# Rescheduling of the attention rows, mean subtraction and weight centring, plus a reworked FFN residual split and a finer-grained final output stage

A Trainium2 kernel in raw Bass for eight cores, reviewed for correctness before it was run.

## The reference

~~~python
import numpy as np
import jax
import jax.numpy as jnp
def _softmax(x, axis=-1):
    return jax.nn.softmax(x, axis=axis)
def _gelu(x):
    return jax.nn.gelu(x, approximate=True)
def _silu(x):
    return jax.nn.silu(x)
def _sigmoid(x):
    return jax.nn.sigmoid(x)
def _layernorm(x, axis=-1, eps=1e-5):
    m = jnp.mean(x, axis=axis, keepdims=True)
    v = jnp.var(x, axis=axis, keepdims=True)
    return (x - m) / jnp.sqrt(v + eps)
def _scatter_add(tgt, idx, src, axis=0):
    return tgt.at[idx].add(src)
def _segment_sum(src, seg, n):
    return jax.ops.segment_sum(src, seg, n)
kernel_name = 'mk_seq_postln_d1_jaxref_1024_00b8c5'
def setup_inputs(seed: int = 0):
    np.random.seed(seed)
    _w = jnp.asarray
    def _L0_attn_setup():
        import jax, jax.numpy as jnp
        import numpy as np
        import math
        E = 1024
        B, T = (8, 2048)
        key = jax.random.key(seed)
        ks = jax.random.split(key, 7)
        s = 1.0 / math.sqrt(E)
        return {'X': jax.random.normal(ks[0], (B, T, E), dtype=jnp.float32), 'Wq': jax.random.uniform(ks[1], (E, E), jnp.float32, -s, s), 'bq': jax.random.uniform(ks[2], (E,), jnp.float32, -s, s), 'Wk': jax.random.uniform(ks[3], (E, E), jnp.float32, -s, s), 'bk': jax.random.uniform(ks[4], (E,), jnp.float32, -s, s), 'Wv': jax.random.uniform(ks[5], (E, E), jnp.float32, -s, s), 'bv': jax.random.uniform(ks[6], (E,), jnp.float32, -s, s)}
    _L0_attn_in = _L0_attn_setup()
    def _L0_ffn_setup():
        import jax, jax.numpy as jnp
        import numpy as np
        GROUP = 16
        EPS = 1e-05
        def _dequant(q, scale):
            w = q.astype(jnp.float32) / 7.5 - 1.0
            return w * jnp.repeat(scale, GROUP, axis=1)
        def _qlora_linear(x, q, scale, bias, la, lb):
            w = _dequant(q, scale)
            base = jnp.einsum('btd,od->bto', x, w) + bias
            lora = jnp.einsum('btr,or->bto', jnp.einsum('btd,rd->btr', x, la), lb)
            return base + lora
        def _layernorm(x, g, b):
            mu = jnp.mean(x, axis=-1, keepdims=True)
            var = jnp.mean(jnp.square(x - mu), axis=-1, keepdims=True)
            return (x - mu) * jax.lax.rsqrt(var + EPS) * g + b
        key = jax.random.key(seed)
        ks = jax.random.split(key, 6)
        D, R, B, T = (1024, 32, 8, 4096)
        x = jax.random.normal(ks[0], (B, T, D), dtype=jnp.float32)
        qweights = jax.random.randint(ks[1], (6, D, D), 0, 16, dtype=jnp.int32)
        scales = jax.random.uniform(ks[2], (6, D, D // GROUP), dtype=jnp.float32)
        biases = jax.random.normal(ks[3], (6, D), dtype=jnp.float32) * 0.02
        lora_a = jax.random.normal(ks[4], (6, R, D), dtype=jnp.float32) * 0.02
        lora_b = jax.random.normal(ks[5], (6, D, R), dtype=jnp.float32) * 0.02
        ln_gamma = jnp.ones((3, D), dtype=jnp.float32)
        ln_beta = jnp.zeros((3, D), dtype=jnp.float32)
        return {'x': x, 'qweights': qweights, 'scales': scales, 'biases': biases, 'lora_a': lora_a, 'lora_b': lora_b, 'ln_gamma': ln_gamma, 'ln_beta': ln_beta}
    _L0_ffn_in = _L0_ffn_setup()
    _d = {
        "L0_attn_X": _L0_attn_in["X"],
        "L0_attn_Wq": _L0_attn_in["Wq"],
        "L0_attn_bq": _L0_attn_in["bq"],
        "L0_attn_Wk": _L0_attn_in["Wk"],
        "L0_attn_bk": _L0_attn_in["bk"],
        "L0_attn_Wv": _L0_attn_in["Wv"],
        "L0_attn_bv": _L0_attn_in["bv"],
        "L0_ffn_qweights": _L0_ffn_in["qweights"],
        "L0_ffn_scales": _L0_ffn_in["scales"],
        "L0_ffn_biases": _L0_ffn_in["biases"],
        "L0_ffn_lora_a": _L0_ffn_in["lora_a"],
        "L0_ffn_lora_b": _L0_ffn_in["lora_b"],
        "L0_ffn_ln_gamma": _L0_ffn_in["ln_gamma"],
        "L0_ffn_ln_beta": _L0_ffn_in["ln_beta"],
    }
    _x0 = _d["L0_attn_X"]
    _d["L0_attn_X"] = jax.random.normal(jax.random.fold_in(jax.random.key(seed), 1), (16, 2048, 1024), dtype=_x0.dtype)
    del _x0
    return _d
def reference(L0_attn_X, L0_attn_Wq, L0_attn_bq, L0_attn_Wk, L0_attn_bk, L0_attn_Wv, L0_attn_bv, L0_ffn_qweights, L0_ffn_scales, L0_ffn_biases, L0_ffn_lora_a, L0_ffn_lora_b, L0_ffn_ln_gamma, L0_ffn_ln_beta):
    def _L0_attn_ref(X, Wq, bq, Wk, bk, Wv, bv):
        import jax, jax.numpy as jnp
        import numpy as np
        import math
        E = 1024
        B, T = (8, 2048)
        q = jnp.einsum('bte,fe->btf', X, Wq) + bq
        k = jnp.einsum('bte,fe->btf', X, Wk) + bk
        v = jnp.einsum('bte,fe->btf', X, Wv) + bv
        scores = jnp.einsum('bie,bje->bij', q, k) / math.sqrt(E)
        i = jnp.arange(scores.shape[-2])[:, None]
        j = jnp.arange(scores.shape[-1])[None, :]
        scores = jnp.where(j > i, -jnp.inf, scores)
        attn = jax.nn.softmax(scores, axis=-2)
        return jnp.einsum('bij,bje->bie', attn, v)
    def _L0_ffn_ref(x, qweights, scales, biases, lora_a, lora_b, ln_gamma, ln_beta):
        import jax, jax.numpy as jnp
        import numpy as np
        GROUP = 16
        EPS = 1e-05
        def _dequant(q, scale):
            w = q.astype(jnp.float32) / 7.5 - 1.0
            return w * jnp.repeat(scale, GROUP, axis=1)
        def _qlora_linear(x, q, scale, bias, la, lb):
            w = _dequant(q, scale)
            base = jnp.einsum('btd,od->bto', x, w) + bias
            lora = jnp.einsum('btr,or->bto', jnp.einsum('btd,rd->btr', x, la), lb)
            return base + lora
        def _layernorm(x, g, b):
            mu = jnp.mean(x, axis=-1, keepdims=True)
            var = jnp.mean(jnp.square(x - mu), axis=-1, keepdims=True)
            return (x - mu) * jax.lax.rsqrt(var + EPS) * g + b
        h = x
        for blk in range(3):
            i0, i1 = (2 * blk, 2 * blk + 1)
            y = _qlora_linear(h, qweights[i0], scales[i0], biases[i0], lora_a[i0], lora_b[i0])
            y = _layernorm(y, ln_gamma[blk], ln_beta[blk])
            y = jax.nn.gelu(y, approximate=False)
            y = _qlora_linear(y, qweights[i1], scales[i1], biases[i1], lora_a[i1], lora_b[i1])
            h = y + h
        return h
    x = L0_attn_X
    x = _layernorm(x + _L0_attn_ref(x, L0_attn_Wq, L0_attn_bq, L0_attn_Wk, L0_attn_bk, L0_attn_Wv, L0_attn_bv), axis=-1)
    x = _layernorm(x + _L0_ffn_ref(x, L0_ffn_qweights, L0_ffn_scales, L0_ffn_biases, L0_ffn_lora_a, L0_ffn_lora_b, L0_ffn_ln_gamma, L0_ffn_ln_beta), axis=-1)
    return x
~~~

## The kernel before

This version passed the check below.

Parts that the change does not touch are left out, as marked.

~~~python
import numpy as np
import ml_dtypes
from contextlib import ExitStack
import concourse.bass as bass
import concourse.mybir as mybir
from concourse.bass_utils import run_bass_kernel_spmd
F32 = mybir.dt.float32
BF16 = mybir.dt.bfloat16
I32 = mybir.dt.int32
AF = mybir.ActivationFunctionType
ALU = mybir.AluOpType
AX = mybir.AxisListType
E = 1024
T = 2048
NSEQ = 2
EC = 8
TT = 512
EPS = 1e-5
NEG = -1.0e30
NBLK = 3
A_XT = 0
A_R0 = 8192
A_H = 10240
A_V = 18432
A_P2 = 26624
A_WV = 28928
A_BT = 33024
A_R = 37120
A_DQ = 43264
A_DO = 47360
A_BVC = 48384
A_MU = 49408
A_RS = 49920
A_SQ = 50432
A_LORA = 50944
POOL_N = 51968
F_H = (A_DQ, 2048, A_H, A_V)
F_HB = (0, 6144, A_H + 4096, A_V + 4096)
F_Y = (A_DO, A_R0, A_H + 6144, A_V + 6144)
F_W = (A_BT, A_WV)
F_RS = (A_P2, A_P2 + 512, A_LORA, A_LORA + 512)
F_SQ = A_P2 + 1024
F_XR = A_R
F_OUT = (A_R + 2048, A_R + 3072, A_R + 4096, A_R + 5120)
C_BQ, C_BK, C_FB, C_GAM, C_BET, C_ONE = 0, 8, 16, 64, 88, 112
C_N = 240
S_EPS = 0
S_U = 8
S_W = 16
S_FBC = 24
S_T = 72
S_CJ = 144
S_ROW = 160
S_DQ = 352
S_FIN = 360
S_N = 440
class Queue:
# ... lines 58 to 62 left out
    def _waits(self, after):
# ... lines 64 to 71 left out
        return todo
    def put(self, fn, *after, sig=True):
        todo = self._waits(after)
        if not sig:
# ... lines 76 to 79 left out
        return (self.sem, self.n)
    def dma(self, slot, out, in_, *after):
        todo = self._waits(after)
        slot.n += 16
        self.items.append((todo, lambda e: e.dma_start(out=out, in_=in_), slot.sem, 16))
        return (slot.sem, slot.n)
    def emit(self, e, last):
        for todo, fn, sem, by in self.items:
            for s, v in todo:
# ... lines 89 to 98 left out
def build_program():
    nc = bass.Bass("TRN2", target_bir_lowering=False)
    din = lambda n, s, d: nc.dram_tensor(n, s, d, kind="ExternalInput").ap()
# ... lines 102 to 112 left out
    out_h = nc.dram_tensor("out", [NSEQ, T, E], F32, kind="ExternalOutput").ap()
    x1s = nc.dram_tensor("x1s", [NSEQ, 4, 128, EC * TT], F32)
    weffs = nc.dram_tensor("weffs", [6, EC, 128, E], BF16)
    with ExitStack() as ctx:
        sbt = lambda n, s, d: ctx.enter_context(nc.sbuf_tensor(n, s, d))
        POOLT = sbt("POOLT", [128, POOL_N], F32)
        CF = sbt("CF", [128, C_N], F32)
        CB = sbt("CB", [128, 384], BF16)
        SM = sbt("SM", [128, S_N], F32)
        HL = sbt("HL", [128, 48], BF16)
        ps = [ctx.enter_context(nc.psum_tensor(f"ps{i}", [128, 512], F32))
# ... lines 124 to 136 left out
        def newsem():
            semn[0] += 1
            return ctx.enter_context(nc.semaphore(f"s{semn[0]}"))
# ... lines 140 to 150 left out
        pieces = []
        def after_groups(n, fn):
            due.append((groups[0] + n, fn))
            due.sort(key=lambda d: d[0])
# ... lines 155 to 165 left out
        def flush_due():
            while due:
                due.pop(0)[1]()
        def mm(out, lhsT, rhs, start, stop, *after, sig=False):
            return pe.put(lambda e: e.matmul(out, lhsT, rhs, start=start, stop=stop),
                          *after, sig=sig)
        def a_act(out, in_, func, *after, bias=0.0, scale=1.0, acc=None):
            return act.put(lambda e: e.activation(out, in_, func, bias=bias, scale=scale,
                                                  accum_out=acc), *after)
        def v_tt(out, a, b, op, *after):
            return dve.put(lambda e: e.tensor_tensor(out, a, b, op), *after)
        def v_ts(out, a, s1, s2, op0, op1, *after):
            return dve.put(lambda e: e.tensor_scalar(out, a, s1, s2, op0, op1), *after)
        def v_ts1(out, a, s1, op0, *after):
            return dve.put(lambda e: e.tensor_scalar(out, a, s1, None, op0), *after)
        def v_stt(out, a, s, b, op0, op1, *after, acc=None, rev=False):
            return dve.put(lambda e: e.scalar_tensor_tensor(
                out, a, s, b, op0, op1, accum_out=acc, reverse1=rev), *after)
# ... lines 184 to 186 left out
        WK = [b16v(A_R + o * 512, 1024) for o in range(EC)]
        WQ = [b16v(A_DQ + o * 512, 1024) for o in range(EC)]
        XT = [[b16v(A_XT + s * 2048 + c * 256, 512) for c in range(EC)] for s in range(4)]
# ... lines 190 to 200 left out
        for o in range(1, EC - 1):
            k_wq[1][o] = (s_q1.sem, s_q1.n)
        s_x = [slot() for _ in range(4)]
        def load_x(seq, ic, s, *after):
            return pool.dma(s_x[s], XT3[s], xsrc[seq][:, :, ic * TT:(ic + 1) * TT], *after)
        k_x = [load_x(0, ic, ic) for ic in range(4)]
        k_wv = [sp.dma(slot(), f32v(A_V + o * 1024, 1024), wv_t[o * 128:(o + 1) * 128, :],
                       k_x[1]) for o in range(EC)]
        k_bv = sp.dma(s_bv, f32v(A_BVC, 1024), bv_h, k_x[1])
        s_lora = slot()
        k_eps = dve.put(lambda e: e.memset(col(S_EPS), EPS))
        hlv = hl[:, 0:32].rearrange("p (w o t) -> p w o t", w=2, t=2)
        bqk = cf[:, C_BQ:C_BQ + 16].rearrange("p (w o) -> p w o", w=2)
        t1 = v_ts1(hlv[:, :, :, 0], bqk, 1.0, ALU.mult, k_cf)
        k_hl = v_tt(hlv[:, :, :, 1], bqk, hlv[:, :, :, 0], ALU.subtract, t1)
        t1 = dve.put(lambda e: e.scalar_tensor_tensor(
            sm[:, S_T:S_T + 8], cf[:, C_BQ:C_BQ + 8], 1.0, cf[:, C_BK:C_BK + 8],
            ALU.mult, ALU.mult, accum_out=col(S_T + 8)))
        b, fr = bank_take()
        mm(ps[b][:, 0:48], ones_f, cf[:, C_FB:C_FB + 48], True, True, k_cf, *fr)
        p1 = mm(ps[b][:, 48:49], ones_f, col(S_T + 8), True, True, t1, sig=True)
        t2 = dve.put(lambda e: e.tensor_reduce(
            sm[:, S_T + 16:S_T + 22], ps[b][:, 0:48].rearrange("p (w c) -> p w c", c=8),
            AX.X, ALU.add), p1)
        k_bqbk = v_ts1(col(S_T + 24), ps[b][:, 48:49], float(E), ALU.mult)
        bank_give(b, k_bqbk)
        k_fb = v_ts1(sm[:, S_FBC:S_FBC + 48], cf[:, C_FB:C_FB + 48], 1.0, ALU.mult)
        for w in (0, 2, 4):
            k_fb = v_ts1(sm[:, S_FBC + w * 8:S_FBC + w * 8 + 8], cf[:, C_FB + w * 8:C_FB + w * 8 + 8],
                         col(S_T + 16 + w), ALU.subtract, t2, k_fb)
        fbc = lambda w, c: col(S_FBC + w * 8 + c)
        gam = lambda n, c: cf[:, C_GAM + n * 8 + c:C_GAM + n * 8 + c + 1]
        bet = lambda n, c: cf[:, C_BET + n * 8 + c:C_BET + n * 8 + c + 1]
        BT = [b16v(A_BT + c * 512, 1024) for c in range(EC)]
        k_bt = [[None, None] for _ in range(EC)]
        for h in range(2):
            bk = [bank_take() for _ in range(EC)]
            for o in range(EC):
                for et in range(EC):
                    p = mm(ps[bk[et][0]][:], WK[o][:, et * 128:(et + 1) * 128],
                           WQ[o][:, h * 512:(h + 1) * 512], o == 0, o == EC - 1,
                           k_wk[o], k_wq[h][o], *(bk[et][1] if o == 0 else ()),
                           sig=o == EC - 1)
                    if o == EC - 1:
                        dst, src = BT[et][:, h * 512:(h + 1) * 512], ps[bk[et][0]][:]
                        if et % 2:
                            t = a_act(dst, src, AF.Copy, p)
                        else:
                            t = dve.put(lambda e, d=dst, s=src: e.tensor_copy(d, s), p)
                        k_bt[et][h] = t
                        bank_give(bk[et][0], t)
            groups[0] += EC
            units[0] += 64
        def small_vec(W, hoff):
            b, fr = bank_take()
            for t in range(EC):
                for o in range(EC):
                    p = mm(ps[b][:, 2 * t:2 * t + 2], W[o][:, t * 128:(t + 1) * 128],
                           hl[:, hoff + 2 * o:hoff + 2 * o + 2], o == 0, o == EC - 1,
                           k_hl, *fr, sig=(t == EC - 1 and o == EC - 1))
            return b, p
        bu, pu = small_vec(WQ, 16)
        t1 = dve.put(lambda e: e.tensor_reduce(
            sm[:, S_T + 32:S_T + 40], ps[bu][:, 0:16].rearrange("p (c t) -> p c t", t=2),
            AX.X, ALU.add), pu)
        bank_give(bu, t1)
        k_u = v_ts1(sm[:, S_U:S_U + 8], sm[:, S_T + 32:S_T + 40], 1.0 / 32, ALU.mult, t1)
        bw, pw = small_vec(WK, 0)
        t1 = dve.put(lambda e: e.tensor_reduce(
            sm[:, S_W:S_W + 8], ps[bw][:, 0:16].rearrange("p (c t) -> p c t", t=2),
            AX.X, ALU.add), pw)
        bank_give(bw, t1)
        k_w = dve.put(lambda e: e.tensor_copy(hl[:, 32:40], sm[:, S_W:S_W + 8]), t1)
        p_wqk = pw
        WV = [b16v(A_WV + c * 512, 1024) for c in range(EC)]
        k_wvc = []
        for c in range(EC):
            st = f32v(A_V + c * 1024, 1024)
            rs = col(S_ROW + c)
            t = a_act(st, st, AF.Copy, k_wv[c], acc=rs)
            t2 = v_ts1(col(S_ROW + 8 + c), rs, 1.0 / E, ALU.mult, t)
            k_wvc.append(v_ts1(WV[c], st, col(S_ROW + 8 + c), ALU.subtract, t2))
        BVC = f32v(A_BVC, 1024)
        def centre_bv(tok):
            t = a_act(BVC, BVC, AF.Copy, tok, acc=col(S_T + 26))
            t2 = v_ts1(col(S_T + 27), col(S_T + 26), 1.0 / E, ALU.mult, t)
            return v_ts1(BVC, BVC, col(S_T + 27), ALU.subtract, t2)
        k_bvc = centre_bv(k_bv)
        s_dq = [[slot(), slot()] for _ in range(2)]
        s_do = [slot(), slot()]
        dq_free = [(p_wqk,), (p_wqk,)]
        do_free = [None, None]
        dq_ld = [None, None]
        dq_ab = [None, None]
        lora_free = [None]
        k_lora = [None]
        k_weff = {}
        def load_lora(first, n):
            la = plb[:, 2 * A_LORA:2 * A_LORA + 1024]
            lb = plb[:, 2 * A_LORA + 1024:2 * A_LORA + 2048]
            pool.dma(s_lora, la[0:32 * n], la_h[first:first + n].rearrange("w r e -> (w r) e"),
                     lora_free[0])
            k_lora[0] = pool.dma(s_lora, lb[0:32 * n],
                                 lb_h[first:first + n].rearrange("w r e -> (w r) e"),
                                 lora_free[0])
        def dq_load(k):
            w, c, s = k // 8, k % 8, k % 2
            a = A_DQ + s * 2048
            k1 = sp.dma(s_dq[s][0], i32v(a, 1024), qw_t[w, c * 128:(c + 1) * 128, :], *dq_free[s])
            k2 = sp.dma(s_dq[s][1], f32v(a + 1024, 1024), sc_t[w, c * 128:(c + 1) * 128, :],
                        *dq_free[s])
            dq_ld[s] = (k1, k2)
        def dq_scale(k):
            s = k % 2
            a = A_DQ + s * 2048
            q = f32v(a, 1024)
            t = a_act(q, i32v(a, 1024), AF.Copy, dq_ld[s][0], bias=-1.0, scale=1.0 / 7.5)
            dq_ab[s] = pool.put(lambda e: e.tensor_tensor(q, q, f32v(a + 1024, 1024), ALU.mult),
                                t, dq_ld[s][1])
# ... lines 320 to 360 left out
        V = [b16v(A_V + t * 512, 1024) for t in range(16)]
# ... lines 362 to 374 left out
        RS = f32v(A_RS, 512)
        SQ = [b16v(a, 512) for a in (A_SQ, A_SQ + 256, *(A_BVC + 256 * s for s in range(4)))]
        NSQ = len(SQ)
        RGA = (A_R0, A_R, A_R + 2048, A_R + 4096)
        RG = [f32v(a, 2048) for a in RGA]
        R = [[f32v(a + c * 512, 512) for c in range(4)] for a in RGA]
# ... lines 381 to 389 left out
        last_pv = [None]
        def h_chunk(seq, jc, xs):
            for ft in range(EC):
                b, fr = bank_take()
# ... lines 394 to 482 left out
        def z_row(row):
# ... lines 484 to 487 left out
            if nb > 1:
                t = dve.put(lambda e: e.reduce_sum(col(ro + 10), sm[:, ro + 6:ro + 6 + nb], AX.X), te)
                z = ro + 10
            t = dve.put(lambda e: e.reciprocal(col(ro + 11), col(z)), t)
            k_v[jt] = a_act(V[jt], V[jt], AF.Copy, t, k_v[jt], scale=col(ro + 11))
        def x_groups(k):
            return (2 * k) % 4, (2 * k + 1) % 4
        k_rl = {}
        def load_r(seq, ic):
            for h, g in enumerate(x_groups(4 * seq + ic)):
                k_rl[(seq, ic, h)] = sp.dma(
                    s_rl[g], RG[g].rearrange("p (c t) -> p c t", t=TT),
                    xsrc[seq][:, 4 * h:4 * h + 4, ic * TT:(ic + 1) * TT], rg_free[g])
        k_xm = {}
        def mean_x(seq, ic, xs):
            b, fr = bank_take()
            for c in range(EC):
                p = mm(ps[b][:], ones_b, XT[xs][c], c == 0, c == EC - 1, k_cb, k_x[ic],
                       *(fr if c == 0 else ()), sig=c == EC - 1)
            xt_read[xs] = p
            t = a_act(mu, ps[b][:], AF.Copy, p, *mu_free)
            bank_give(b, t)
            group_end(8)
            mb = bass.AP(POOLT, A_MU, [[POOL_N, 128], [0, 2], [1, 512]])
            mu_free.clear()
            def piece(h, g, i):
                r3 = RG[g][:, i * 1024:(i + 1) * 1024].rearrange("p (c t) -> p c t", t=TT)
                tok = pool.put(lambda e: e.tensor_tensor(r3, r3, mb, ALU.subtract),
                               t, k_rl[(seq, ic, h)])
                k_xm[(seq, ic, 2 * h + i)] = tok
                mu_free.append(tok)
            subs[:] = [lambda h=h, g=g, i=i: piece(h, g, i)
                       for h, g in enumerate(x_groups(4 * seq + ic)) for i in range(2)]
        subs = []
        def sub_piece():
            if subs:
                subs.pop(0)()
        def pv_chunk(seq, ic):
            k = 4 * seq + ic
            gs = x_groups(k)
            vb = [None]
            def var_mm(c, q, t):
                if c == 0:
                    vb[0], fr = bank_take()
                else:
                    fr = ()
                p = mm(ps[vb[0]][:], ones_b, SQ[q], c == 0, c == EC - 1, t, *fr, sig=True)
                sq_free[q] = p
                if c == EC - 1:
                    finish(p)
            def finish(p):
                while pieces:
                    pieces.pop(0)()
                t = a_act(RS, ps[vb[0]][:], AF.Ln, p, k_eps, *rs_free, bias=col(S_EPS))
                bank_give(vb[0], t)
                t = a_act(RS, RS, AF.Exp, t, scale=-0.5)
                rb = bass.AP(POOLT, A_RS, [[POOL_N, 128], [0, 2], [1, 512]])
                rs_free.clear()
                def piece(h, g, i):
                    r3 = RG[g][:, i * 1024:(i + 1) * 1024].rearrange("p (c t) -> p c t", t=TT)
                    ta = pool.put(lambda e: e.tensor_tensor(r3, r3, rb, ALU.mult), t, *k_r)
                    rs_free.append(ta)
                    if i == 1:
                        rg_free[g] = pool.dma(s_rs[g], x1s[seq, ic, :, h * 2048:(h + 1) * 2048],
                                              RG[g], ta)
                        k_x1[(seq, ic, h)] = rg_free[g]
                for h, g in enumerate(gs):
                    for i in range(2):
                        pieces.append(lambda h=h, g=g, i=i: piece(h, g, i))
            k_r = []
            for et in range(EC):
# ... lines 559 to 561 left out
                for jt in range(n):
                    lo = 128 * (jt - 4 * ic) if jt >= 4 * ic else 0
                    u += (512 - lo) / 512
                    p = mm(ps[b][:, lo:512], V[jt][:, et * 128:(et + 1) * 128], P(jt, ic, lo, 512),
                           jt == 0, jt == n - 1, k_v[jt], k_p[(jt, ic)],
                           *(fr if jt == 0 else ()), sig=jt == n - 1)
                last_pv[0] = p
                r = R[gs[et // 4]][et % 4]
                t = v_tt(r, ps[b][:], r, ALU.add, p, k_xm[(seq, ic, et // 2)])
                k_r.append(t)
                bank_give(b, t)
                q = sqn[0] % NSQ
                sqn[0] += 1
                ta = a_act(SQ[q], r, AF.Square, t, sq_free[q], k_v[15])
                after_groups(3, lambda c=et, q=q, ta=ta: var_mm(c, q, ta))
                if et == EC - 1:
                    k_r.append(ta)
                group_end(u)
                if et == 3 and 1 <= ic < 3:
                    while pieces:
                        pieces.pop(0)()
                    load_r(seq, ic + 1)
                if et == 7 and ic < 3:
                    for _ in range(4):
                        pieces.append(sub_piece)
        FH = [f32v(a, 4096) for a in F_H]
        FHs = [[f32v(F_H[t] + c * 512, 512) for c in range(EC)] for t in range(4)]
        FLO = [[b16v(F_H[t] + c * 512, 512) for c in range(EC)] for t in range(4)]
        FHB = [[b16v(F_HB[t] + c * 256, 512) for c in range(EC)] for t in range(4)]
        FY = [[b16v(F_Y[t] + c * 256, 512) for c in range(EC)] for t in range(4)]
        FW = [[b16v(F_W[s] + c * 512, 1024) for c in range(EC)] for s in range(2)]
        FRS = [f32v(a, 512) for a in F_RS]
        FSQ = [b16v(F_SQ + s * 256, 512) for s in range(5)]
        FXR = [f32v(F_XR + s * 512, 512) for s in range(4)]
        FOUT = [f32v(a, 1024) for a in F_OUT]
        s_fh = [slot() for _ in range(4)]
        s_fw = [[slot(), slot()] for _ in range(2)]
        s_xr = [slot() for _ in range(4)]
        s_out = [slot() for _ in range(4)]
        fh_free, fhb_free, fy_free = [()] * 4, [()] * 4, [()] * 4
        fw_free = [(), ()]
        k_fh, k_hb, k_fw = {}, {t: [None] * EC for t in range(4)}, {}
        def load_h(g, t):
            k_fh[t] = sp.dma(s_fh[t], FH[t], x1s[g, t], k_x1[(g, t, 0)], k_x1[(g, t, 1)],
                             *fh_free[t])
        def cast_h(t):
            for i in range(2):
                tok = dve.put(lambda e, i=i: e.tensor_copy(
                    b16v(F_HB[t] + i * 1024, 2048), f32v(F_H[t] + i * 2048, 2048)),
                    k_fh[t], *fhb_free[t])
                k_hb[t][4 * i:4 * i + 4] = [tok] * 4
        def cast_piece(t, i):
            tok = a_act(b16v(F_HB[t] + i * 512, 1024), f32v(F_H[t] + i * 1024, 1024), AF.Copy,
                        k_fh[t], *fhb_free[t])
            k_hb[t][2 * i:2 * i + 2] = [tok] * 2
        def load_w(w):
            s = w % 2
            ks = []
            for h in range(2):
                ks.append(sp.dma(s_fw[s][h],
                                 b16v(F_W[s] + h * 2048, 4096).rearrange("p (c o) -> p c o", o=E),
                                 weffs[w, 4 * h:4 * h + 4].rearrange("c p o -> p c o"),
                                 k_weff[w][6], k_weff[w][7], *fw_free[s]))
            k_fw[w] = [ks[c // 4] for c in range(EC)]
        def ffn_prefetch():
            assert not slots_bg
            fh_free[0] = dq_free[0] + dq_free[1]
            fh_free[1] = (xt_read[1], xt_read[2])
            fhb_free[0], fhb_free[1] = (xt_read[0],), (xt_read[3],)
            fw_free[0], fw_free[1] = (p_hlast[0],), (p_vlast[0],)
            load_h(0, 0)
            load_w(0)
            load_h(0, 1)
            load_w(1)
            after_groups(8, lambda: cast_h(0))
            after_groups(10, lambda: late_cast())
        def late_cast():
            fhb_free[1] = (xt_read[3],)
            cast_h(1)
        p_hlast, p_vlast = [None], [None]
# ... lines 642 to 646 left out
        for n in range(49):
            slots_bg.append((200 + 40.0 * n, lambda n=n: dq_slot(n)))
        for seq in range(NSEQ):
            sl = slots[seq]
            k_h = [[] for _ in range(4)]
            k_v = [None] * 16
            if seq == 0:
                for jc in range(4):
                    h_chunk(seq, jc, sl[jc])
                c_bias(seq, sl)
                load_r(0, 0)
                load_r(0, 1)
                for ic in range(4):
                    v_chunk(seq, ic, sl[ic])
            else:
                for ic in range(4):
                    h_chunk(seq, ic, sl[ic])
                    if ic == 0:
                        k_bvc = centre_bv(sp.dma(s_bv, BVC, bv_h, *sq_free))
                        load_r(1, 0)
                    if ic == 2:
                        while pieces:
                            pieces.pop(0)()
                        load_r(1, 1)
                    v_chunk(seq, ic, sl[ic])
                c_bias(seq, sl)
            k_x_next = [None] * 4
            prev = None
            mean_x(seq, 0, sl[0])
            for _ in range(4):
                pieces.append(sub_piece)
            for ic in range(4):
                if ic == 3 and seq == 1:
                    ffn_prefetch()
                for jt in (range(0, 5), range(5, 9), range(9, 13), range(13, 16))[ic]:
                    row = s_row(jt, sl)
                    if prev is not None:
                        z_row(prev)
                    prev = row
                    if seq == 0 and jt % 4 == 3:
                        k_x_next[jt // 4] = load_x(1, jt // 4, jt // 4, xt_read[jt // 4])
                if ic == 3:
                    z_row(prev)
                while subs:
                    sub_piece()
                if ic + 1 < 4:
                    mean_x(seq, ic + 1, sl[ic + 1])
                pv_chunk(seq, ic)
            if seq == 0:
                k_x = k_x_next
        p_att = last_pv[0]
        assert not slots_bg
        fh_free[2], fh_free[3] = (p_att,), (p_att,)
        fhb_free[2], fhb_free[3] = (p_att,), (p_att,)
        fy_free[0] = (do_free[0], do_free[1], p_att)
        fy_free[1] = (rg_free[0], p_att)
        fy_free[2], fy_free[3] = (p_att,), (p_att,)
        frs_free = [(p_att,)] * 4
        fsq_free = [p_att] * 5
        act_att = (act.sem, act.n)
        cnt = {"sq": 0, "rs": 0, "xr": 0, "out": 0}
        finals = []
        gel_q, gel_now, res_q = [], [], []
        credit = [0.0, 0.0]
        def pre(rate, res_rate):
            credit[0] = min(credit[0] + rate, 1.0)
            if gel_q and credit[0] >= 1.0:
                credit[0] -= 1.0
                gel_now.append(gel_q.pop(0)())
            credit[1] = min(credit[1] + res_rate, 1.0)
            if res_q and credit[1] >= 1.0:
                credit[1] -= 1.0
                gel_now.append(res_q.pop(0))
        def post():
            while gel_now:
                gel_now.pop(0)()
        def y1(t, n):
            w = 2 * n
            s = w % 2
            sb = [None]
            k_g[t] = [None] * EC
            def stat_mm(o, q, tok):
                if o == 0:
                    sb[0], fr = bank_take()
                else:
                    fr = ()
                p = mm(ps[sb[0]][:], ones_b, FSQ[q], o == 0, o == EC - 1, tok, *fr, sig=True)
                fsq_free[q] = p
                if o == EC - 1:
                    finish(p)
            def finish(p):
                i = cnt["rs"] % 4
                cnt["rs"] += 1
                assert frs_free[i] is not None
                tl = a_act(FRS[i], ps[sb[0]][:], AF.Ln, p, *frs_free[i], bias=col(S_EPS))
                bank_give(sb[0], tl)
                te = a_act(FRS[i], FRS[i], AF.Exp, tl, scale=-0.5)
                frs_free[i] = None
                def step(o):
                    tm = v_tt(FY[t][o], FY[t][o], FRS[i], ALU.mult, te)
                    if o == EC - 1:
                        frs_free[i] = (tm,)
                    def gelu():
                        k_g[t][o] = a_act(FY[t][o], FY[t][o], AF.Gelu, tm, bias=bet(n, o),
                                          scale=gam(n, o))
                    return gelu
                after_groups(1, lambda: gel_q.extend(
                    [lambda o=o: step(o) for o in range(EC)]))
            for o in range(EC):
                pre(0.625, 0.6)
                b, fr = bank_take()
                for c in range(EC):
                    p = mm(ps[b][:], FW[s][c][:, o * 128:(o + 1) * 128], FHB[t][c],
                           c == 0, c == EC - 1, k_fw[w][c], k_hb[t][c],
                           *(fr if c == 0 else ()), sig=c == EC - 1)
                late = sq_free if (cnt["sq"] == 4) else ()
                ty = a_act(FY[t][o], ps[b][:], AF.Identity, p, k_fb,
                           *(fy_free[t] if o == 0 else ()), *late, bias=fbc(w, o))
                bank_give(b, ty)
                q = cnt["sq"] % 5
                cnt["sq"] += 1
                tq = v_tt(FSQ[q], FY[t][o], FY[t][o], ALU.mult, ty, fsq_free[q])
                post()
                after_groups(3, lambda o=o, q=q, tq=tq: stat_mm(o, q, tq))
                group_end(8)
            fw_free[s] = (p,)
            fhb_free[t] = (p,)
        def gelus_of(t):
            while None in k_g[t]:
                if not gel_q and not gel_now:
                    due.pop(0)[1]()
                    continue
                if gel_q:
                    gel_now.append(gel_q.pop(0)())
                post()
        def y2(t, n, g):
            w = 2 * n + 1
            s = w % 2
            hb = [None] * EC
            gelus_of(t)
            for o in range(EC):
                pre(1.0, 0.0)
                b, fr = bank_take()
                for c in range(EC):
                    p = mm(ps[b][:], FW[s][c][:, o * 128:(o + 1) * 128], FY[t][c],
                           c == 0, c == EC - 1, k_fw[w][c], k_g[t][c],
                           *(fr if c == 0 else ()), sig=c == EC - 1)
                h = FHs[t][o]
                th = v_stt(h, ps[b][:], fbc(w, o), h, ALU.add, ALU.add, p, k_fh[t])
                bank_give(b, th)
                post()
                hb[o] = a_act(FHB[t][o], h, AF.Copy, th, *fhb_free[t])
                if n == 1:
                    q = cnt["xr"] % 4
                    cnt["xr"] += 1
                    kx = sp.dma(s_xr[q], FXR[q], x1s[g, t, :, o * 512:(o + 1) * 512],
                                *xr_free[q])
                    tr = pool.put(lambda e, h=h, q=q: e.tensor_tensor(h, h, FXR[q], ALU.add),
                                  kx, hb[o], th)
                    xr_free[q] = (tr,)
                    k_res[t][o] = tr
                group_end(8)
            k_hb[t] = hb
            fw_free[s] = (p,)
            fy_free[t] = (p,)
        def split_res(t):
            def step(o):
                r = FHs[t][o]
                ta = a_act(FHB[t][o], r, AF.Identity, k_res[t][o], *fhb_free[t], bias=fbc(5, o))
                k_hi[t][o] = ta
                k_lo[t][o] = v_stt(FLO[t][o], r, fbc(5, o), FHB[t][o], ALU.add, ALU.subtract, ta)
            res_q.extend([lambda o=o: step(o) for o in range(EC)])
        def y3(t, g):
            gelus_of(t)
            while None in k_lo[t]:
                res_q.pop(0)()
            for pair in range(2):
                i = cnt["out"] % 2
                cnt["out"] += 1
                fo = S_FIN + 40 * i
                bks, tb = [], []
                for k2 in range(4):
                    ts, h = 2 * pair + k2 // 2, k2 % 2
                    tsl = slice(ts * 128, (ts + 1) * 128)
                    pre(1.0, 0.6)
                    b, fr = bank_take()
                    for c in range(EC):
                        mm(ps[b][:], FY[t][c][:, tsl], FW[1][c][:, h * 512:(h + 1) * 512],
                           c == 0, False, k_fw[5][c], k_g[t][c], *(fr if c == 0 else ()))
                    for k in range(4):
                        c = 4 * h + k
                        o = ps[b][:, k * 128:(k + 1) * 128]
                        mm(o, FHB[t][c][:, tsl], eye_b, False, False, k_hi[t][c])
                        p = mm(o, FLO[t][c][:, tsl], eye_b, False, k == 3, k_lo[t][c], sig=k == 3)
                    bks.append(b)
                    tb.append(dve.put(lambda e, b=b, k2=k2, fo=fo: e.bn_stats(
                        sm[:, fo + 6 * k2:fo + 6 * k2 + 6], ps[b][:]), p, *fin_free[i]))
                    post()
                    if k2 % 2:
                        j = k2 // 2
                        tb.append(dve.put(lambda e, fo=fo, j=j: e.bn_aggr(
                            sm[:, fo + 24 + 2 * j:fo + 26 + 2 * j],
                            sm[:, fo + 12 * j:fo + 12 * j + 12]), *tb))
                    group_end(10)
                two = lambda a: sm[:, fo + a:fo + a + 2]
                mv = sm[:, fo + 24:fo + 28].rearrange("p (t v) -> p t v", v=2)
                mean, var = mv[:, :, 0], mv[:, :, 1]
                ve, y, a, c2, nm = (two(x) for x in (28, 30, 32, 34, 36))
                t1 = v_ts1(ve, var, EPS, ALU.add, *tb)
                yi, vi = smi[:, fo + 30:fo + 32], smi[:, fo + 28:fo + 30]
                t1 = v_ts1(yi, vi, 1, ALU.logical_shift_right, t1)
                t1 = v_ts(yi, yi, -1, 0x5f3759df, ALU.mult, ALU.add, t1)
                for _ in range(3):
                    t1 = v_stt(a, y, -0.5, y, ALU.mult, ALU.mult, t1)
                    t1 = v_tt(c2, a, ve, ALU.mult, t1)
                    t1 = v_stt(y, c2, 1.5, y, ALU.add, ALU.mult, t1)
                t1 = v_stt(nm, mean, -1.0, y, ALU.mult, ALU.mult, t1)
                fin_free[i] = []
                for j in range(2):
                    q = (2 * cnt["out"] + j) % 4
                    for h in range(2):
                        b = bks[2 * j + h]
                        ta = a_act(FOUT[q][:, h * 512:(h + 1) * 512], ps[b][:], AF.Identity, t1,
                                   *fout_free[q], bias=col(fo + 36 + j), scale=col(fo + 30 + j))
                        bank_give(b, ta)
                    fin_free[i].append(ta)
                    row0 = t * TT + (2 * pair + j) * 128
                    k_out = pool.dma(s_out[q], out_h[g, row0:row0 + 128, :], FOUT[q], ta)
                    fout_free[q] = (k_out,)
                    finals.append(k_out)
            fw_free[1] = (p,)
            fy_free[t] = (p,)
            fhb_free[t] = (p,)
            fh_free[t] = (p,)
        k_g = {}
        fin_free = [[], []]
        xr_free = [(rg_free[1],)] * 4
        fout_free = [(rg_free[2],), (rg_free[2],), (rg_free[3],), (rg_free[3],)]
        for g in range(NSEQ):
            for n in range(NBLK):
                k_res = {t: [None] * EC for t in range(4)} if n == 1 else (k_res if n else {})
                k_hi = {t: [None] * EC for t in range(4)}
                k_lo = {t: [None] * EC for t in range(4)}
                for t in range(4):
                    if g == 0 and n == 0:
                        if t == 0:
                            load_h(0, 2)
                            load_h(0, 3)
                        if t in (1, 2):
                            cast_h(t + 1)
                    y1(t, n)
                    if n == 0 and g == 0 and t == 0:
                        while pieces:
                            pieces.pop(0)()
                        xr_free = [(rg_free[1],)] * 4
                        fout_free = [(rg_free[2],), (rg_free[2],), (rg_free[3],), (rg_free[3],)]
                    if n == 2:
                        split_res(t)
# ... lines 905 to 908 left out
                for t in range(4):
                    if n < 2:
                        y2(t, n, g)
                    else:
                        y3(t, g)
                        if g == 0:
# ... lines 915 to 940 left out
_CACHE = {}
# ... lines 942 to 965 left out
def kernel(**inputs):
    X = np.ascontiguousarray(np.asarray(inputs["L0_attn_X"], dtype=np.float32))
# ... lines 968 to 979 left out
~~~

## The change

The change moves work off busy stretches. Value-weight centring runs behind the first H chunks, score rows run further ahead of the P·V chunks, and the mean-subtraction pieces are keyed by chunk so that they can be queued later.
In the FFN, the last bias is folded into block 1's output bias. The final residual is then split by viewing the upper half of each fp32 word as bf16, and only the low part is computed, into the activation buffer.
The very last tile finishes in smaller groups, shares normalisation between the Scalar and Vector engines, and stores half rows through the sync queue.

~~~diff
--- before.py
+++ after.py
@@ -227,8 +227,11 @@
         k_fb = v_ts1(sm[:, S_FBC:S_FBC + 48], cf[:, C_FB:C_FB + 48], 1.0, ALU.mult)
         for w in (0, 2, 4):
             k_fb = v_ts1(sm[:, S_FBC + w * 8:S_FBC + w * 8 + 8], cf[:, C_FB + w * 8:C_FB + w * 8 + 8],
                          col(S_T + 16 + w), ALU.subtract, t2, k_fb)
+        k_fb = v_tt(sm[:, S_FBC + 24:S_FBC + 32], sm[:, S_FBC + 24:S_FBC + 32],
+                    cf[:, C_FB + 40:C_FB + 48], ALU.add, k_fb)
+        k_fb = v_ts1(sm[:, S_T + 56:S_T + 64], cf[:, C_FB + 40:C_FB + 48], -1.0, ALU.mult, k_fb)
         fbc = lambda w, c: col(S_FBC + w * 8 + c)
         gam = lambda n, c: cf[:, C_GAM + n * 8 + c:C_GAM + n * 8 + c + 1]
         bet = lambda n, c: cf[:, C_BET + n * 8 + c:C_BET + n * 8 + c + 1]
         BT = [b16v(A_BT + c * 512, 1024) for c in range(EC)]
@@ -273,20 +276,20 @@
         k_w = dve.put(lambda e: e.tensor_copy(hl[:, 32:40], sm[:, S_W:S_W + 8]), t1)
         p_wqk = pw
         WV = [b16v(A_WV + c * 512, 1024) for c in range(EC)]
         k_wvc = []
-        for c in range(EC):
-            st = f32v(A_V + c * 1024, 1024)
-            rs = col(S_ROW + c)
-            t = a_act(st, st, AF.Copy, k_wv[c], acc=rs)
-            t2 = v_ts1(col(S_ROW + 8 + c), rs, 1.0 / E, ALU.mult, t)
-            k_wvc.append(v_ts1(WV[c], st, col(S_ROW + 8 + c), ALU.subtract, t2))
         BVC = f32v(A_BVC, 1024)
+        def centre_wv():
+            for c in range(EC):
+                st = f32v(A_V + c * 1024, 1024)
+                rs = col(S_ROW + c)
+                t = a_act(st, st, AF.Copy, k_wv[c], acc=rs)
+                t2 = v_ts1(col(S_ROW + 8 + c), rs, 1.0 / E, ALU.mult, t)
+                k_wvc.append(v_ts1(WV[c], st, col(S_ROW + 8 + c), ALU.subtract, t2))
         def centre_bv(tok):
             t = a_act(BVC, BVC, AF.Copy, tok, acc=col(S_T + 26))
             t2 = v_ts1(col(S_T + 27), col(S_T + 26), 1.0 / E, ALU.mult, t)
             return v_ts1(BVC, BVC, col(S_T + 27), ALU.subtract, t2)
-        k_bvc = centre_bv(k_bv)
         s_dq = [[slot(), slot()] for _ in range(2)]
         s_do = [slot(), slot()]
         dq_free = [(p_wqk,), (p_wqk,)]
         do_free = [None, None]
@@ -515,14 +518,14 @@
                 tok = pool.put(lambda e: e.tensor_tensor(r3, r3, mb, ALU.subtract),
                                t, k_rl[(seq, ic, h)])
                 k_xm[(seq, ic, 2 * h + i)] = tok
                 mu_free.append(tok)
-            subs[:] = [lambda h=h, g=g, i=i: piece(h, g, i)
+            subs[(seq, ic)] = [lambda h=h, g=g, i=i: piece(h, g, i)
                        for h, g in enumerate(x_groups(4 * seq + ic)) for i in range(2)]
-        subs = []
-        def sub_piece():
-            if subs:
-                subs.pop(0)()
+        subs = {}
+        def sub_piece(k):
+            if subs[k]:
+                subs[k].pop(0)()
         def pv_chunk(seq, ic):
             k = 4 * seq + ic
             gs = x_groups(k)
             vb = [None]
@@ -576,18 +579,19 @@
                 after_groups(3, lambda c=et, q=q, ta=ta: var_mm(c, q, ta))
                 if et == EC - 1:
                     k_r.append(ta)
                 group_end(u)
-                if et == 3 and 1 <= ic < 3:
+                if (ic, et) in ((1, 7), (2, 5)):
                     while pieces:
                         pieces.pop(0)()
                     load_r(seq, ic + 1)
                 if et == 7 and ic < 3:
-                    for _ in range(4):
-                        pieces.append(sub_piece)
+                    after_groups(1 if ic == 0 else 3, lambda: pieces.extend(
+                        [lambda: sub_piece((seq, ic + 1))] * 4))
         FH = [f32v(a, 4096) for a in F_H]
         FHs = [[f32v(F_H[t] + c * 512, 512) for c in range(EC)] for t in range(4)]
-        FLO = [[b16v(F_H[t] + c * 512, 512) for c in range(EC)] for t in range(4)]
+        FHI = [[b16v(F_H[t] + c * 512, 1024).rearrange("p (k w) -> p k w", w=2)[:, :, 1]
+                for c in range(EC)] for t in range(4)]
         FHB = [[b16v(F_HB[t] + c * 256, 512) for c in range(EC)] for t in range(4)]
         FY = [[b16v(F_Y[t] + c * 256, 512) for c in range(EC)] for t in range(4)]
         FW = [[b16v(F_W[s] + c * 512, 1024) for c in range(EC)] for s in range(2)]
         FRS = [f32v(a, 512) for a in F_RS]
@@ -623,9 +627,10 @@
                                  weffs[w, 4 * h:4 * h + 4].rearrange("c p o -> p c o"),
                                  k_weff[w][6], k_weff[w][7], *fw_free[s]))
             k_fw[w] = [ks[c // 4] for c in range(EC)]
         def ffn_prefetch():
-            assert not slots_bg
+            while slots_bg:
+                slots_bg.pop(0)[1]()
             fh_free[0] = dq_free[0] + dq_free[1]
             fh_free[1] = (xt_read[1], xt_read[2])
             fhb_free[0], fhb_free[1] = (xt_read[0],), (xt_read[3],)
             fw_free[0], fw_free[1] = (p_hlast[0],), (p_vlast[0],)
@@ -652,8 +657,11 @@
             k_v = [None] * 16
             if seq == 0:
                 for jc in range(4):
                     h_chunk(seq, jc, sl[jc])
+                    if jc == 2:
+                        centre_wv()
+                k_bvc = centre_bv(k_bv)
                 c_bias(seq, sl)
                 load_r(0, 0)
                 load_r(0, 1)
                 for ic in range(4):
@@ -673,25 +681,27 @@
             k_x_next = [None] * 4
             prev = None
             mean_x(seq, 0, sl[0])
             for _ in range(4):
-                pieces.append(sub_piece)
+                pieces.append(lambda k=(seq, 0): sub_piece(k))
             for ic in range(4):
                 if ic == 3 and seq == 1:
                     ffn_prefetch()
-                for jt in (range(0, 5), range(5, 9), range(9, 13), range(13, 16))[ic]:
+                for jt in (range(0, 6), range(6, 10), range(10, 16), ())[ic]:
                     row = s_row(jt, sl)
                     if prev is not None:
                         z_row(prev)
                     prev = row
-                    if seq == 0 and jt % 4 == 3:
+                    if seq == 0 and jt in (3, 7, 11):
                         k_x_next[jt // 4] = load_x(1, jt // 4, jt // 4, xt_read[jt // 4])
-                if ic == 3:
+                if ic == 2:
                     z_row(prev)
-                while subs:
-                    sub_piece()
+                while subs[(seq, ic)]:
+                    sub_piece((seq, ic))
                 if ic + 1 < 4:
                     mean_x(seq, ic + 1, sl[ic + 1])
+                    if seq == 0 and ic == 2:
+                        k_x_next[3] = load_x(1, 3, 3, xt_read[3])
                 pv_chunk(seq, ic)
             if seq == 0:
                 k_x = k_x_next
         p_att = last_pv[0]
@@ -703,21 +713,21 @@
         fy_free[2], fy_free[3] = (p_att,), (p_att,)
         frs_free = [(p_att,)] * 4
         fsq_free = [p_att] * 5
         act_att = (act.sem, act.n)
-        cnt = {"sq": 0, "rs": 0, "xr": 0, "out": 0}
+        cnt = {"sq": 0, "rs": 0, "xr": 0, "out": 0, "fo": 0}
         finals = []
         gel_q, gel_now, res_q = [], [], []
         credit = [0.0, 0.0]
         def pre(rate, res_rate):
-            credit[0] = min(credit[0] + rate, 1.0)
+            credit[0] = min(credit[0] + rate, 1.75)
             if gel_q and credit[0] >= 1.0:
                 credit[0] -= 1.0
                 gel_now.append(gel_q.pop(0)())
-            credit[1] = min(credit[1] + res_rate, 1.0)
+            credit[1] = min(credit[1] + res_rate, 1.75)
             if res_q and credit[1] >= 1.0:
                 credit[1] -= 1.0
-                gel_now.append(res_q.pop(0))
+                res_q.pop(0)()
         def post():
             while gel_now:
                 gel_now.pop(0)()
         def y1(t, n):
@@ -752,9 +762,9 @@
                     return gelu
                 after_groups(1, lambda: gel_q.extend(
                     [lambda o=o: step(o) for o in range(EC)]))
             for o in range(EC):
-                pre(0.625, 0.6)
+                pre(0.75, 0.75)
                 b, fr = bank_take()
                 for c in range(EC):
                     p = mm(ps[b][:], FW[s][c][:, o * 128:(o + 1) * 128], FHB[t][c],
                            c == 0, c == EC - 1, k_fw[w][c], k_hb[t][c],
@@ -794,9 +804,13 @@
                 h = FHs[t][o]
                 th = v_stt(h, ps[b][:], fbc(w, o), h, ALU.add, ALU.add, p, k_fh[t])
                 bank_give(b, th)
                 post()
-                hb[o] = a_act(FHB[t][o], h, AF.Copy, th, *fhb_free[t])
+                if n == 1:
+                    hb[o] = a_act(FHB[t][o], h, AF.Identity, th, *fhb_free[t],
+                                  bias=col(S_T + 56 + o))
+                else:
+                    hb[o] = a_act(FHB[t][o], h, AF.Copy, th, *fhb_free[t])
                 if n == 1:
                     q = cnt["xr"] % 4
                     cnt["xr"] += 1
                     kx = sp.dma(s_xr[q], FXR[q], x1s[g, t, :, o * 512:(o + 1) * 512],
@@ -810,35 +824,35 @@
             fw_free[s] = (p,)
             fy_free[t] = (p,)
         def split_res(t):
             def step(o):
-                r = FHs[t][o]
-                ta = a_act(FHB[t][o], r, AF.Identity, k_res[t][o], *fhb_free[t], bias=fbc(5, o))
-                k_hi[t][o] = ta
-                k_lo[t][o] = v_stt(FLO[t][o], r, fbc(5, o), FHB[t][o], ALU.add, ALU.subtract, ta)
+                k_lo[t][o] = v_tt(FHB[t][o], FHs[t][o], FHI[t][o], ALU.subtract, k_res[t][o],
+                                  *fhb_free[t])
             res_q.extend([lambda o=o: step(o) for o in range(EC)])
         def y3(t, g):
             gelus_of(t)
             while None in k_lo[t]:
                 res_q.pop(0)()
-            for pair in range(2):
+            last = g == NSEQ - 1 and t == 3
+            for pair in ([0, 1], [2], [3]) if last else ([0, 1], [2, 3]):
                 i = cnt["out"] % 2
+                np_ = len(pair)
                 cnt["out"] += 1
                 fo = S_FIN + 40 * i
                 bks, tb = [], []
-                for k2 in range(4):
-                    ts, h = 2 * pair + k2 // 2, k2 % 2
+                for k2 in range(2 * np_):
+                    ts, h = pair[k2 // 2], k2 % 2
                     tsl = slice(ts * 128, (ts + 1) * 128)
-                    pre(1.0, 0.6)
+                    pre(1.0, 1.0)
                     b, fr = bank_take()
                     for c in range(EC):
                         mm(ps[b][:], FY[t][c][:, tsl], FW[1][c][:, h * 512:(h + 1) * 512],
                            c == 0, False, k_fw[5][c], k_g[t][c], *(fr if c == 0 else ()))
                     for k in range(4):
                         c = 4 * h + k
                         o = ps[b][:, k * 128:(k + 1) * 128]
-                        mm(o, FHB[t][c][:, tsl], eye_b, False, False, k_hi[t][c])
-                        p = mm(o, FLO[t][c][:, tsl], eye_b, False, k == 3, k_lo[t][c], sig=k == 3)
+                        mm(o, FHI[t][c][:, tsl], eye_b, False, False, k_res[t][c])
+                        p = mm(o, FHB[t][c][:, tsl], eye_b, False, k == 3, k_lo[t][c], sig=k == 3)
                     bks.append(b)
                     tb.append(dve.put(lambda e, b=b, k2=k2, fo=fo: e.bn_stats(
                         sm[:, fo + 6 * k2:fo + 6 * k2 + 6], ps[b][:]), p, *fin_free[i]))
                     post()
@@ -847,34 +861,44 @@
                         tb.append(dve.put(lambda e, fo=fo, j=j: e.bn_aggr(
                             sm[:, fo + 24 + 2 * j:fo + 26 + 2 * j],
                             sm[:, fo + 12 * j:fo + 12 * j + 12]), *tb))
                     group_end(10)
-                two = lambda a: sm[:, fo + a:fo + a + 2]
-                mv = sm[:, fo + 24:fo + 28].rearrange("p (t v) -> p t v", v=2)
+                two = lambda a: sm[:, fo + a:fo + a + np_]
+                mv = sm[:, fo + 24:fo + 24 + 2 * np_].rearrange("p (t v) -> p t v", v=2)
                 mean, var = mv[:, :, 0], mv[:, :, 1]
                 ve, y, a, c2, nm = (two(x) for x in (28, 30, 32, 34, 36))
                 t1 = v_ts1(ve, var, EPS, ALU.add, *tb)
-                yi, vi = smi[:, fo + 30:fo + 32], smi[:, fo + 28:fo + 30]
+                yi, vi = smi[:, fo + 30:fo + 30 + np_], smi[:, fo + 28:fo + 28 + np_]
                 t1 = v_ts1(yi, vi, 1, ALU.logical_shift_right, t1)
                 t1 = v_ts(yi, yi, -1, 0x5f3759df, ALU.mult, ALU.add, t1)
                 for _ in range(3):
                     t1 = v_stt(a, y, -0.5, y, ALU.mult, ALU.mult, t1)
                     t1 = v_tt(c2, a, ve, ALU.mult, t1)
                     t1 = v_stt(y, c2, 1.5, y, ALU.add, ALU.mult, t1)
                 t1 = v_stt(nm, mean, -1.0, y, ALU.mult, ALU.mult, t1)
                 fin_free[i] = []
-                for j in range(2):
-                    q = (2 * cnt["out"] + j) % 4
+                for j in range(np_):
+                    q = cnt["fo"] % 4
+                    cnt["fo"] += 1
+                    row0 = t * TT + pair[j] * 128
+                    out = out_h[g, row0:row0 + 128, :]
                     for h in range(2):
                         b = bks[2 * j + h]
-                        ta = a_act(FOUT[q][:, h * 512:(h + 1) * 512], ps[b][:], AF.Identity, t1,
-                                   *fout_free[q], bias=col(fo + 36 + j), scale=col(fo + 30 + j))
+                        hs = slice(h * 512, (h + 1) * 512)
+                        if last and h == 1:
+                            ta = v_ts(FOUT[q][:, hs], ps[b][:], col(fo + 30 + j),
+                                      col(fo + 36 + j), ALU.mult, ALU.add, t1, *fout_free[q])
+                        else:
+                            ta = a_act(FOUT[q][:, hs], ps[b][:], AF.Identity, t1, *fout_free[q],
+                                       bias=col(fo + 36 + j), scale=col(fo + 30 + j))
                         bank_give(b, ta)
-                    fin_free[i].append(ta)
-                    row0 = t * TT + (2 * pair + j) * 128
-                    k_out = pool.dma(s_out[q], out_h[g, row0:row0 + 128, :], FOUT[q], ta)
-                    fout_free[q] = (k_out,)
-                    finals.append(k_out)
+                        fin_free[i].append(ta)
+                        if last:
+                            finals.append(sp.dma(slot(), out[:, hs], FOUT[q][:, hs], ta))
+                    if not last:
+                        k_out = pool.dma(s_out[q], out, FOUT[q], ta)
+                        fout_free[q] = (k_out,)
+                        finals.append(k_out)
             fw_free[1] = (p,)
             fy_free[t] = (p,)
             fhb_free[t] = (p,)
             fh_free[t] = (p,)
@@ -884,9 +908,8 @@
         fout_free = [(rg_free[2],), (rg_free[2],), (rg_free[3],), (rg_free[3],)]
         for g in range(NSEQ):
             for n in range(NBLK):
                 k_res = {t: [None] * EC for t in range(4)} if n == 1 else (k_res if n else {})
-                k_hi = {t: [None] * EC for t in range(4)}
                 k_lo = {t: [None] * EC for t in range(4)}
                 for t in range(4):
                     if g == 0 and n == 0:
                         if t == 0:
~~~

## The check

The check is the build for the chip, then a run in the instruction-level simulator with its race detector on. The run must end, and the outputs must be finite and agree with the reference within bounds. The ways it can end:

A. it passes
B. a data race: two accesses to the same memory (SBUF, PSUM or DRAM) that nothing orders, a PSUM bank conflict among them
C. a semaphore race: a wait that different increments can meet, or an increment or clear that is not ordered with a wait and can change what the wait sees
D. deadlock or hang: instructions wait on each other for ever, whether the build finds the cycle, the simulator stops, or the run times out
E. NaN or inf turns up in an output or on the way
F. wrong values: finite, but they differ from the reference by more than the check allows
G. a read of memory that was never written or still holds another tile's data, or an access out of bounds
H. the build refuses the kernel: no space, an operand or instruction that the hardware rules do not allow, or a check of the builder such as low-precision accumulation
I. the chip stops the program with an error

## The review, before the run

Every wait visible here names a token from an instruction already placed in a queue, so a cycle of waits is unlikely. The real risk is a token captured before its producer is emitted: a `None` or stale token would be a silent race.

**Least trusted place: `ffn_prefetch` against `y1(0, 0)`.**
- `cast_h(0)` is due `after_groups(8, ...)` and `late_cast` after 10. Rows 13 to 15 used to add three groups before `pv_chunk(1, 3)`, giving 11. Now `ic == 3` has no rows and no `mean_x`, so exactly 8 groups pass.
- If `group_end` increments and then runs everything due at or below the count, `cast_h(0)` is emitted at the end of `et == 7`. `k_hb[0]` is then filled before `y1` reads it. A strict comparison would leave `None` and a race on `FHB[0]`. The body is not shown; the inclusive form is the natural one.
- `late_cast` lands in the second group of `y1(0, 0)`, well before `y1(1, 0)`.

**`fy_free[1] = (rg_free[0], p_att)`.** `rg_free[0]` must come from the store of `pv_chunk(1, 2)`. Its `finish` falls due two groups into `pv_chunk(1, 3)`. The second piece sets `rg_free[0]`, and six more groups remain. Safe.

**XT reuse.** Slots 0, 1 and 2 reload at rows 3, 7 and 11. `mean_x` for 0, 1 and 2 is emitted before each of those. Slot 3 reloads after `mean_x(0, 3)`, waiting on its `xt_read[3]`, and rows 12 to 15 are earlier on the PE. Safe.

**P, V and row order.**
- `pv_chunk(ic)` needs normalised V rows below 4(ic+1). `z_row` has reached rows 4, 8, 15 and 15, against 3, 7, 11 and 15 needed.
- P takes 8704 words in total. The 2304-word `A_P2` area equals the peak need beyond freed H blocks (6400−4096 at row 7). This suggests P storage never relied on an earlier P·V chunk, so running rows 13 to 15 earlier should not overwrite live P.

**RG groups.** `load_r(seq, 2)` at `(1, 7)` and `load_r(seq, 3)` at `(2, 5)` first drain `pieces`, so `rg_free` comes from the chunk two back. Sub-pieces for those chunks run only later, so `k_rl` exists. The list for `ic` is emptied before the next `mean_x` overwrites `mu`. Leftover `sub_piece` calls find an empty list and do nothing.

**Centring.** `k_wvc` is filled after `jc == 2` and `k_bvc` before `c_bias`. Both come before the first `v_chunk`. The `S_ROW` scratch is ordered before `s_row` through the PE waits on `k_wvc`.

**Bias algebra.** `fbc(3)` becomes b3+b5. The bf16 copy in block 1 subtracts b5 through `S_T + 56`. The fp32 residual keeps b5, and `y3` adds none. Columns 128 to 135 of `SM` lie inside the scratch area, and no visible line reuses them.

**Residual split.** `FHI` takes odd bf16 elements, the high half of each word, with a step of two; that is legal for a stationary operand. The difference is exact in fp32, and rounding it to bf16 leaves about 2^-16 relative error. `FHB[t]` is overwritten only after `fhb_free[t]`, the last matmul of `y1(t, 2)`. `FHI` matmuls wait on `k_res`, `FHB` matmuls on `k_lo`. `fh_free[t]` follows both.

**Last tile.**
- Groups [0,1], [2], [3] use `fin_free` indices 0, 1, 0. Both the ACT and DVE readers are now recorded there.
- The four `cnt["fo"]` slots are distinct. Each half-row DMA waits on its own writer and has its own semaphore, eight extra in all.
- ACT and DVE read different PSUM banks. `ps*rstd + nm` equals the ACT form.
- Slices of width one for the statistics are well formed.

**Credits.** Draining is faster than before, so the `frs_free` assertion has more slack. `ffn_prefetch` is reached at roughly 2270 units against a last background threshold of 2120, so its new drain loop should find nothing.

Chances: A 0.85, B 0.06, C 0.01, D 0.01, E 0.01, F 0.03, G 0.01, H 0.02, I 0.00.

Forecast: A.

## The result

The version passed the check. It also gave the right result on a Trainium2 chip.

## An earlier try

An earlier version of this change failed with a semaphore race:

~~~text
SemaphoreRace: Pool (I-1263) waits for semaphore $170 s71 >= 16, which can be met by SP (I-424) (incremented it to 16) and also by SP (I-428) (incremented it to 32): on hardware the wait may pass after either.
~~~

From that version to this one:

~~~diff
--- before.py
+++ after.py
@@ -596,19 +596,18 @@
         FW = [[b16v(F_W[s] + c * 512, 1024) for c in range(EC)] for s in range(2)]
         FRS = [f32v(a, 512) for a in F_RS]
         FSQ = [b16v(F_SQ + s * 256, 512) for s in range(5)]
         FXR = [f32v(F_XR + s * 512, 512) for s in range(4)]
         FOUT = [f32v(a, 1024) for a in F_OUT]
         s_fh = [slot() for _ in range(4)]
         s_fw = [[slot(), slot()] for _ in range(2)]
         s_xr = [slot() for _ in range(4)]
         s_out = [slot() for _ in range(4)]
-        s_tail = [slot(), slot()]
         fh_free, fhb_free, fy_free = [()] * 4, [()] * 4, [()] * 4
         fw_free = [(), ()]
         k_fh, k_hb, k_fw = {}, {t: [None] * EC for t in range(4)}, {}
         def load_h(g, t):
             k_fh[t] = sp.dma(s_fh[t], FH[t], x1s[g, t], k_x1[(g, t, 0)], k_x1[(g, t, 1)],
                              *fh_free[t])
         def cast_h(t):
             for i in range(2):
                 tok = dve.put(lambda e, i=i: e.tensor_copy(
@@ -888,19 +887,19 @@
                         if last and h == 1:
                             ta = v_ts(FOUT[q][:, hs], ps[b][:], col(fo + 30 + j),
                                       col(fo + 36 + j), ALU.mult, ALU.add, t1, *fout_free[q])
                         else:
                             ta = a_act(FOUT[q][:, hs], ps[b][:], AF.Identity, t1, *fout_free[q],
                                        bias=col(fo + 36 + j), scale=col(fo + 30 + j))
                         bank_give(b, ta)
                         fin_free[i].append(ta)
                         if last:
-                            finals.append(sp.dma(s_tail[h], out[:, hs], FOUT[q][:, hs], ta))
+                            finals.append(sp.dma(slot(), out[:, hs], FOUT[q][:, hs], ta))
                     if not last:
                         k_out = pool.dma(s_out[q], out, FOUT[q], ta)
                         fout_free[q] = (k_out,)
                         finals.append(k_out)
             fw_free[1] = (p,)
             fy_free[t] = (p,)
             fhb_free[t] = (p,)
             fh_free[t] = (p,)
         k_g = {}
~~~

## Why

**Final stores: the place an earlier try decides.** `dma` does `slot.n += 16` and returns `(slot.sem, slot.n)`. The last tile has four row groups and two halves, so it issues eight stores.

The earlier try sent them through `s_tail[h]`, four per slot. Their tokens were therefore 16, 32, 48 and 64 on one semaphore, and nothing ordered one store's completion before the next store's issue. The tool named this: Pool "waits for semaphore $170 s71 >= 16", which two SP increments can meet.

The passing version calls `sp.dma(slot(), ...)` for each half row, so each semaphore receives one increment of 16. The Trainium skill's page "DMA: Bandwidth & Descriptors" gives the hardware reason: a DMA's 16 is a count of engines finishing independently, so a later DMA can fill an earlier one's count.

Reuse of `s_out[q]` in the other tiles is sound. `fout_free[q] = (k_out,)` makes the next writer of `FOUT[q]` wait for the store, and the next store waits for that writer.

**Output buffers in the last tile.** `fout_free[q]` is not updated when `last` is true, so the four `q` values must differ. Seven tiles come first, with four row groups each, so `cnt["fo"]` runs from 28 to 31 and `q` is 0, 1, 2, 3. The old formula `(2 * cnt["out"] + j) % 4` would give 2, 3, 0, 2 and overwrite a buffer whose store may still be reading it (not run).

**Scratch statistics.** `fin_free[i].append(ta)` now sits inside the `h` loop. Left outside, only the Vector engine's token would be recorded in the last tile, and the Scalar reader of the same columns would be missing from the list (not run).

**XT slot 3.** Row 15 now precedes `mean_x(0, 3)`. The change limits the row reloads to `jt in (3, 7, 11)` and issues the slot 3 load after `mean_x`, with `xt_read[3]` set by it. Keeping `jt % 4 == 3` would have loaded the next sequence without waiting for that reader (not run).

**Mean pieces.** `while subs[(seq, ic)]` empties the list before `mean_x(seq, ic + 1)` rewrites `mu`, so `mu_free` holds every reader. `subs[(seq, ic + 1)]` exists before `pv_chunk(seq, ic)` queues its calls. Those lambdas capture the locals of one call, not a loop variable.

**Folded bias.** Both new operations rebind `k_fb`. The wait on `k_fb` in `y1` therefore also covers the negated bias that `y2` reads on the same Scalar queue. Pool's addition into `h` waits on `hb[o]`, so the bf16 copy is taken first.

**Residual split.** `FHI` is the upper half of each fp32 word. The remainder is exact in fp32 and is rounded to bf16 into `FHB` after `*fhb_free[t]`, which by then is the last matmul of `y1(t, 2)`. `y3` empties `res_q` for its tile before it uses `k_lo[t]`, and `fh_free[t]` follows the last read of `FHI`.

**Cast before use.** `after_groups(8, ...)` must fire within the eight groups of `pv_chunk(1, 3)`, because no rows remain there. The race-free run is consistent with that.

**Not settled.** The runs do not show how many groups of margin the casts have, or whether the new `while slots_bg` loop ever finds work. They also do not show whether the earlier try would have lost data on a chip: if Pool also waited for 64, all four stores on that slot would have been covered.

## On a chip

The result states that this version also gave the right result on a Trainium2 chip, so the question is answered for that run. It does not cover every interleaving: the skill's DMA page says that engines post their increments independently, so a shared count can be right in one run and early in another. Nothing shown gives the time the change saved.

## The review in hindsight

The forecast was right. The step that the earlier try bears out is "Each half-row DMA waits on its own writer and has its own semaphore, eight extra in all." A semaphore for each store is what the earlier try lacked; its stores did wait on their own writers. The note that the four `cnt["fo"]` slots are distinct matters as much, because the last tile never updates `fout_free[q]`; the review did not connect the two.

It put least trust in the `ffn_prefetch` timing, while the known failure lay in the final stores. It did not say why reusing `s_out[q]` is safe when reusing a slot in the last tile would not be. Putting those two cases side by side would have turned a correct observation into an argument.

The remark that P storage "suggests" no dependence on an earlier P·V chunk is an inference from sizes. The slack claimed for the `frs_free` assertion is an inference from drain rates. Both are consistent with the pass. The sizes were counted, but neither the placement of P nor the number of draining calls was traced.

## What to carry to other kernels

When several DMAs share a semaphore and a wait takes less than their total, check that the ones it counts complete before any further one is issued; if nothing enforces that, give each its own semaphore or wait for the total of those that can be in flight, because a wait for 16 can be met by a later transfer. When a reordering moves a buffer's last reader, move the reload that waits for that reader as well. When a loop's group size changes, recompute by hand every slot index derived from the group counter, above all where the buffer's free token is no longer updated.
